# A change to a kernel

A Trainium2 kernel in Tile. Each change is traced through the code before it is run; then its result is given, and at the end why.

## The inputs

From the reference program:

~~~python
kernel_name = 'mk_conv_seq_d2_conv_nhwc256_4ca787'
~~~

The reference program's inputs, by name, type and shape:

~~~text
x: float32 [4, 64, 256, 256]
L0_conv_z: float32 [1, 256, 33]
L0_conv_Xw1: float32 [33, 64]
L0_conv_Xb1: float32 [64]
L0_conv_Xw2: float32 [64, 64]
L0_conv_Xb2: float32 [64]
L0_conv_Xw3: float32 [64, 64]
L0_conv_Xb3: float32 [64]
L0_conv_Xwo: float32 [64, 64]
L0_conv_Xfreq: float32 [1, 64]
L0_conv_Yw1: float32 [33, 64]
L0_conv_Yb1: float32 [64]
L0_conv_Yw2: float32 [64, 64]
L0_conv_Yb2: float32 [64]
L0_conv_Yw3: float32 [64, 64]
L0_conv_Yb3: float32 [64]
L0_conv_Ywo: float32 [64, 64]
L0_conv_Yfreq: float32 [1, 64]
L0_conv_bias: float32 [64]
L1_conv_weights: float32 [64, 256, 256]
L1_conv_gamma: float32 [64]
L1_conv_beta: float32 [64]
~~~

## The kernel

This version passes the check below.

~~~python
import math
from contextlib import ExitStack
import concourse.bass as bass
import concourse.tile as tile
from concourse import bass_isa, mybir
from concourse._compat import with_exitstack
F32 = mybir.dt.float32
AF = mybir.ActivationFunctionType
ALU = mybir.AluOpType
RED = bass_isa.ReduceOp
PSUM = bass.MemoryType.PSUM
DRAM = bass.MemoryType.DRAM
B, C, S = 4, 64, 256
P = 128
EMB = 33
FFT = 2 * S
GW = S + P // 2
COPIES = 4
H = P // 2
BN_EPS = 1e-5
COL = slice(0, 7, 2)
ROW0 = slice(2, 7, 2)
ROW1 = slice(0, 7, 3)
ROUND = 1.5 * 2.0**23
PI2 = 6.283185005
@with_exitstack
def conv_scores_bn_kernel(
    ctx: ExitStack,
    tc: tile.TileContext,
    xT: bass.AP,
    wl: bass.AP,
    zT: bass.AP,
    fw: bass.AP,
    fb: bass.AP,
    decay: bass.AP,
    decay0: bass.AP,
    chan: bass.AP,
    eye: bass.AP,
    out: bass.AP,
):
    nc = tc.nc
    const = ctx.enter_context(tc.tile_pool(name="const", bufs=1))
    dram = ctx.enter_context(tc.tile_pool(name="dram", bufs=1, space=DRAM))
    ld = ctx.enter_context(tc.tile_pool(name="ld", bufs=3))
    wk = ctx.enter_context(tc.tile_pool(name="wk", bufs=2))
    sm = ctx.enter_context(tc.tile_pool(name="sm", bufs=3))
    xts, ws, hs = {}, {}, {}
    def load_xt(c, v, n):
        if not n:
            xts[c, v] = ld.tile([P, 4, S], F32, tag=f"xt{v}", name=f"xt_{c}_{v}", bufs=4)
        part = bass.ts(n, 2)
        nc.sync.dma_start(xts[c, v][:, part], xT[c, v, :, part])
    PARTS = ((0, 0), (1, 0), (0, 1), (1, 1))
    def load_w(c):
        w = ld.tile([P, 10, H], F32, tag="w", name=f"w_{c}", bufs=2)
        nc.sync.dma_start(w, wl[c])
        ws[c] = w
    ctx.enter_context(tc.manual_schedule())
    zT_sb = const.tile([EMB, S], F32, name="zT_sb")
    nc.sync.dma_start(zT_sb, zT)
    fw_sb = const.tile([P, 4, P], F32, name="fw_sb")
    nc.scalar.dma_start(fw_sb[:EMB, 0, :], fw[:EMB, 0, :])
    fb_sb = const.tile([P, 4], F32, name="fb_sb")
    nc.sync.dma_start(fb_sb, fb)
    nc.scalar.dma_start(fw_sb[:, 1:, :], fw[:, 1:, :])
    eps = const.tile([P, 1], F32, name="eps")
    nc.vector.memset(eps, BN_EPS)
    ones = const.tile([P, H], F32, name="ones")
    nc.vector.memset(ones, 1.0)
    each = const.tile([P, 2, P], F32, name="each")
    nc.vector.memset(each[:, 0], -1.0 / (B * S * S))
    nc.vector.memset(each[:, 1], 1.0 / (B * S * S))
    warm = const.tile([P, 1], F32, name="warm")
    nc.scalar.activation(warm, eps, AF.Sin)
    decay0_sb = const.tile([P, 2, S], F32, name="decay0_sb")
    nc.sync.dma_start(decay0_sb, decay0)
    decay_sb = const.tile([P, S], F32, name="decay_sb")
    nc.sync.dma_start(decay_sb, decay)
    for part in PARTS:
        load_xt(0, *part)
    eye_sb = const.tile([P, P], F32, name="eye_sb")
    nc.sync.dma_start(eye_sb, eye)
    chan_sb = const.tile([P, 3, C], F32, name="chan_sb")
    nc.sync.dma_start(chan_sb.rearrange("p a c -> p (a c)"), chan.to_broadcast([P, 3 * C]))
    load_w(0)
    for part in PARTS:
        load_xt(1, *part)
    g_sb = const.tile([P, GW], F32, name="g_sb")
    nc.vector.memset(g_sb[:, S:], 0.0)
    g0_sb = const.tile([P, 2, GW], F32, name="g0_sb")
    nc.vector.memset(g0_sb[:, :, S:], 0.0)
    turns = const.tile([P, 1], F32, name="turns")
    g_dram = dram.tile([COPIES, C, 2, GW], F32, name="g_dram")
    hs[0] = ld.tile([P, 2, GW], F32, tag="toep", name="toep_0")
    with tc.tile_pool(name="fps", bufs=4, space=PSUM) as fps:
        nc.vector.tensor_scalar(turns, fb_sb[:, 3:4], 1.0 / (2.0 * math.pi), None, ALU.mult)
        halves = [zT_sb[:, bass.ts(n, P)] for n in range(2)]
        for layer in range(3):
            for n in range(2):
                rhs = halves[n]
                K = rhs.shape[0]
                ph = fps.tile([P, P], F32, tag="ph", name=f"ph_{layer}_{n}")
                nc.tensor.matmul(ph, lhsT=fw_sb[:K, layer, :], rhs=rhs, start=True, stop=True)
                a = wk.tile([P, P], F32, tag="fa", name=f"fa_{layer}_{n}")
                nc.vector.tensor_scalar(
                    a, ph, fb_sb[:, layer : layer + 1], turns, ALU.add, ALU.mult
                )
                k = wk.tile([P, P], F32, tag="fk", name=f"fk_{layer}_{n}")
                nc.vector.tensor_scalar(k, a, ROUND, None, ALU.add)
                nc.vector.scalar_tensor_tensor(a, k, ROUND, a, ALU.subtract, ALU.subtract)
                h = wk.tile([P, P], F32, tag="fh", name=f"fh_{layer}_{n}", bufs=4)
                nc.scalar.activation(h, a, AF.Sin, scale=-PI2)
                halves[n] = h
        for a in (1, 0):
            ph = fps.tile([P, S], F32, tag="ph0", name=f"ph0_{a}", bufs=3)
            for n in range(2):
                weights = fw_sb[:, 3, a * C : a * C + 1].to_broadcast([P, P])
                nc.tensor.matmul(
                    ph[:, bass.ts(n, P)], lhsT=weights, rhs=halves[n], start=True, stop=True
                )
            nc.vector.tensor_tensor(g0_sb[:, a, :S], ph, decay0_sb[:, a], ALU.mult)
            for n in range(2):
                row = g0_sb[H * n : H * n + 1, a, 32 * n :]
                src = bass.AP(row.tensor, row.offset, [row.ap[0], [1, 32], [1, S]])
                queue = nc.scalar if n else nc.sync
                queue.dma_start(hs[0][bass.ts(n, 32), a, :S], src)
        ph = fps.tile([P, S], F32, tag="ph0", name="ph_out", bufs=3)
        for n in range(2):
            nc.tensor.matmul(
                ph[:, bass.ts(n, P)], lhsT=fw_sb[:, 3, :], rhs=halves[n], start=True, stop=True
            )
        nc.vector.tensor_tensor(g_sb[:, :S], ph, decay_sb, ALU.mult)
        for a in (1, 0):
            nc.vector.tensor_copy(hs[0][H:, a, :S], hs[0][:H, a, :S])
        for n in range(3):
            idle = fps.tile([P, 3, P], F32, tag="idle", name=f"idle_{n}", bufs=1)
            nc.tensor.matmul(idle, lhsT=fw_sb[:, 3, :], rhs=fw_sb[:, 1:, :], start=True, stop=True)
    for a in (1, 0):
        queue = nc.scalar if a else nc.sync
        queue.dma_start(
            g_dram[:, :, a, :].rearrange("n c g -> c n g"),
            g_sb[bass.ts(a, C), None, :].to_broadcast([C, COPIES, GW]),
        )
    gam = const.tile([P, C], F32, name="gam")
    nc.vector.tensor_scalar(gam, chan_sb[:, 1, :], -0.5, None, ALU.mult)
    def load_h(c, n):
        if not n:
            hs[c] = ld.tile([P, 2, GW], F32, tag="toep", name=f"toep_{c}")
        src = bass.AP(
            g_dram.tensor, g_dram.offset + c * 2 * GW + 16 * n,
            [[4 + C * 2 * GW, COPIES], [1, 4], [1, GW + S]],
        )
        rows = hs[c][bass.ts(n, 16)].rearrange("p a r -> p (a r)")
        nc.sync.dma_start(rows[:, : GW + S], src)
    def copy_h(c):
        toep = hs[c]
        nc.scalar.copy(toep[H:, :, :S], toep[:H, :, :S])
    ps = ctx.enter_context(tc.tile_pool(name="ps", bufs=8, space=PSUM))
    st8, zs = {}, {}
    def conv_z(c, m):
        toep = hs[c]
        p1 = [ps.tile([P, 2, S], F32, tag="ps", name=f"p1_{c}_{m}_{u}") for u in range(2)]
        for k in range(2):
            for i in range(4):
                for t in range(4):
                    u, v = t % 2, t // 2
                    rows = bass.ts(u, H)
                    nc.tensor.matmul(
                        p1[u][bass.ts(v, H), k, : S - H * i],
                        lhsT=xts[c, v][rows, i, bass.ts(2 * m + k, H)],
                        rhs=toep[rows, 1, H * i : S], start=(i == 0), stop=(i == 3),
                    )
        return p1
    def copy_z(c, m, p1):
        for u in range(2):
            nc.scalar.copy(zs[c][:, u, bass.ts(m, 2), :], p1[u][:, :, ::-1])
    def conv_x0(c, z, parts=range(2)):
        xt = [xts[c, v] for v in range(2)]
        toep, x0 = hs[c], st8[c][0]
        for m in parts:
            p2 = [ps.tile([P, 2, S], F32, tag="ps", name=f"p2_{c}_{m}_{v}") for v in range(2)]
            for i in range(2):
                for k in range(4):
                    for t in range(4):
                        v, u = t % 2, t // 2
                        rows = bass.ts(v, H)
                        nc.tensor.matmul(
                            p2[v][bass.ts(u, H), i, : S - H * k],
                            lhsT=z[rows, u, k, bass.ts(2 * m + i, H)],
                            rhs=toep[rows, 0, H * k : S], start=(k == 0), stop=(k == 3),
                        )
            for v in range(2):
                part = bass.ts(m, 2)
                nc.vector.scalar_tensor_tensor(
                    x0[:, v, part], xt[v][:, part], chan_sb[:, 0, c : c + 1],
                    p2[v][:, :, ::-1], ALU.mult, ALU.add,
                )
    def begin(c):
        x0 = wk.tile([P, 2, 4, S], F32, tag="x0", name=f"x0_{c}", bufs=5)
        red0 = sm.tile([P, B, 2], F32, tag="red0", name=f"red0_{c}")
        sp = wk.tile([P, B, S], F32, tag="sp", name=f"sp_{c}")
        pr = wk.tile([P, B, S], F32, tag="pr", name=f"pr_{c}")
        rd = wk.tile([P, B, S], F32, tag="rd", name=f"rd_{c}")
        st8[c] = (x0, red0, sp, pr, rd)
    banks = []
    def gram(c, v, weighed=True, between=None):
        xb = st8[c][0].rearrange("p v i (t s) -> p v i t s", s=H)
        gs = [ps.tile([P, 8, H], F32, tag="ps", name=f"g_{c}_{v}_{u}") for u in range(2)]
        for places in (
            ((0, slice(0, 3), slice(0, 5, 2)), (1, slice(1, 4), slice(2, 7, 2))),
            ((2, slice(2, 4), slice(3, 7, 3)), (3, slice(0, 4, 3), slice(0, 4, 3))),
        ):
            for i in range(4):
                for n in range(4):
                    u, h = n % 2, n // 2
                    rows = bass.ts(u, H)
                    m, t, o = places[h]
                    nc.tensor.matmul(
                        gs[u][bass.ts(h, H), o, :],
                        lhsT=xb[rows, v, i, m, :], rhs=xb[rows, v, i, t, :],
                        start=(i == 0), stop=(i == 3),
                    )
                if between and i == 1:
                    between()
                    between = None
        if not weighed:
            banks.extend(gs)
            return
        for u in range(2):
            weigh(c, 2 * v + u, gs[u])
        if c < BY_PE:
            for u in range(2):
                spread(c, 2 * v + u)
    def weigh(c, b, g, rows_last=True):
        _, red0, _, pr, _ = st8[c]
        w = ws[c]
        def products():
            nc.vector.scalar_tensor_tensor(
                pr[:, b].rearrange("p (t s) -> p t s", s=H), g[:, COL, :], 1.0 / math.sqrt(S),
                w[:, 6:10, :], ALU.mult, ALU.mult,
            )
        if not rows_last:
            products()
        for n, part in enumerate((ROW0, ROW1)):
            junk = wk.tile([P, 3, H], F32, tag="junk", name=f"junk_{c}_{b}_{n}")
            nc.vector.scalar_tensor_tensor(
                junk, g[:, part, :], 1.0 / math.sqrt(S), w[:, 3 * n : 3 * n + 3, :],
                ALU.mult, ALU.mult, accum_out=red0[:, b, n : n + 1],
            )
        if rows_last:
            products()
    def spread(c, b):
        _, red0, sp, pr, _ = st8[c]
        for n in range(2):
            part = bass.ts(n, P)
            nc.vector.scalar_tensor_tensor(
                sp[:, b, part], eye_sb, red0[:, b, n : n + 1], pr[:, b, part],
                ALU.mult, ALU.add,
            )
    def all_sum(c):
        _, _, sp, _, rd = st8[c]
        nc.gpsimd.partition_all_reduce(
            rd.rearrange("p b s -> p (b s)"), sp.rearrange("p b s -> p (b s)"), P, RED.add
        )
    def pick_red(c):
        rd = st8[c][4].rearrange("p (v u) s -> p v u s", u=2)
        nc.scalar.copy(rd[H:, :, 0, :], rd[H:, :, 1, :])
    def add_red(c):
        x0, _, _, _, rd = st8[c]
        mom = sm.tile([P, 8], F32, tag="mom", name=f"mom_{c}")
        for v in range(2):
            nc.vector.scalar_tensor_tensor(
                x0[:, v], x0[:, v], 1.0, rd[:, 2 * v, None, :].to_broadcast([P, 4, S]),
                ALU.mult, ALU.add, accum_out=mom[:, v : v + 1],
            )
        nc.gpsimd.partition_all_reduce(mom[:, 2:4], mom[:, 0:2], P, RED.add)
        return mom
    BY_PE = C - 2
    def red_by_pe(c, v, together=True):
        _, red0, _, pr, _ = st8[c]
        rp = ps.tile([P, S], F32, tag="ps", name=f"rp_{c}_{v}")
        def of_rows(u):
            nc.tensor.matmul(
                rp[bass.ts(u, H)], lhsT=ones, rhs=pr[:, 2 * v + u], start=True, stop=False
            )
        def of_columns(u, n):
            nc.tensor.matmul(
                rp[bass.ts(u, H), bass.ts(n, P)],
                lhsT=red0[:, 2 * v + u, n : n + 1].to_broadcast([P, H]),
                rhs=eye_sb, start=False, stop=(n == 1),
            )
        if together:
            for u in range(2):
                of_rows(u)
            for n in range(2):
                for u in range(2):
                    of_columns(u, n)
        else:
            for u in range(2):
                of_rows(u)
                for n in range(2):
                    of_columns(u, n)
        return rp
    def add_red_of(c, v, rp, mom):
        x0 = st8[c][0]
        nc.vector.scalar_tensor_tensor(
            x0[:, v], x0[:, v], 1.0, rp[:, None, :].to_broadcast([P, 4, S]),
            ALU.mult, ALU.add, accum_out=mom[:, v : v + 1],
        )
    def minus_mean(mom):
        nc.scalar.activation(mom[:, 4:5], mom[:, 2:3], AF.Identity, bias=mom[:, 3:4])
        nc.scalar.activation(mom[:, 5:6], mom[:, 4:5], AF.Identity, scale=-1.0 / (B * S * S))
    def squares(c, mom, v):
        sq = wk.tile([P, 4, S], F32, tag="sq", name=f"sq_{c}_{v}", bufs=1)
        nc.scalar.activation(
            sq, st8[c][0][:, v], AF.Square, bias=mom[:, 5:6], accum_out=mom[:, 6 + v : 7 + v]
        )
    def sum_squares(c, mom):
        tot = sm.tile([P, 3], F32, tag="tot", name=f"tot_{c}")
        nc.gpsimd.partition_all_reduce(tot[:, 0:2], mom[:, 6:8], P, RED.add)
        return tot
    def root(c, tot):
        n = 1.0 / (B * S * S)
        nc.scalar.activation(tot[:, 2:3], tot[:, 0:1], AF.Identity, bias=tot[:, 1:2])
        r = sm.tile([P, 1], F32, tag="r", name=f"r_{c}")
        nc.scalar.activation(r, tot[:, 2:3], AF.Sqrt, bias=eps, scale=n)
        v = sm.tile([P, 1], F32, tag="v", name=f"v_{c}")
        nc.scalar.activation(v, tot[:, 2:3], AF.Identity, bias=eps, scale=n)
        return v, r
    def newton(c, v, r):
        nc.vector.reciprocal(r, r)
        u = sm.tile([P, 1], F32, tag="u", name=f"u_{c}")
        nc.vector.tensor_scalar(u, v, r, r, ALU.mult, ALU.mult)
        nc.vector.tensor_scalar(u, u, -3.0, r, ALU.add, ALU.mult)
        return u
    def scale_shift(c, mom, v, r):
        return scale_shift_of(c, mom, newton(c, v, r))
    def scale_shift_of(c, mom, u):
        g = sm.tile([P, 1], F32, tag="g", name=f"g_{c}")
        nc.vector.tensor_scalar(g, u, gam[:, c : c + 1], None, ALU.mult)
        sh = sm.tile([P, 1], F32, tag="sh", name=f"sh_{c}")
        nc.vector.tensor_scalar(
            sh, g, mom[:, 5:6], chan_sb[:, 2, c : c + 1], ALU.mult, ALU.add
        )
        return g, sh
    def finish(c, g, sh, v, n, vector=False, queue=nc.sync):
        part = bass.ts(n, 2)
        o = wk.tile([P, 2, S], F32, tag="o", name=f"o_{c}_{v}_{n}", bufs=8)
        y = st8[c][0][:, v, part]
        if vector:
            nc.vector.tensor_scalar(o, y, g, sh, ALU.mult, ALU.add)
        else:
            nc.scalar.activation(o, y, AF.Identity, bias=sh, scale=g)
        queue.dma_start(out[c, v, n], o)
    N1 = 1.0 / (B * S * S)
    def sum_first(mom):
        nc.gpsimd.partition_all_reduce(mom[:, 2:3], mom[:, 0:1], P, RED.add)
    def first_mean(mom):
        nc.scalar.activation(mom[:, 5:6], mom[:, 2:3], AF.Identity, scale=-2.0 * N1)
    def sum_second(c, mom):
        sums = sm.tile([P, 8], F32, tag="sums", name=f"sums_{c}", bufs=2)
        nc.gpsimd.partition_all_reduce(sums[:, 1:2], mom[:, 1:2], P, RED.add)
        return sums
    def drift(mom, sums):
        d, dd = sums[:, 4:5], sums[:, 5:6]
        nc.vector.tensor_scalar(d, sums[:, 1:2], mom[:, 2:3], N1, ALU.subtract, ALU.mult)
        nc.vector.tensor_scalar(dd, d, d, -BN_EPS, ALU.mult, ALU.add)
    def root_of_rest(c, mom, sums):
        e = sums[:, 6:7]
        nc.scalar.activation(
            mom[:, 5:6], sums[:, 4:5], AF.Identity, bias=mom[:, 5:6], scale=-1.0
        )
        nc.scalar.activation(e, sums[:, 5:6], AF.Identity, scale=-1.0)
        nc.scalar.activation(sums[:, 7:8], sums[:, 2:3], AF.Identity, bias=sums[:, 3:4])
        v = sm.tile([P, 1], F32, tag="v", name=f"v_{c}")
        nc.scalar.activation(v, sums[:, 7:8], AF.Identity, bias=e, scale=N1)
        return square_root(c, v)
    def square_root(c, v):
        r = sm.tile([P, 1], F32, tag="r", name=f"r_{c}")
        nc.scalar.activation(r, v, AF.Sqrt)
        return v, r
    def sum_of(c, name, cols):
        total = ps.tile([P, 1], F32, tag="ps", name=f"{name}_{c}")
        for n, (sign, col) in enumerate(cols):
            nc.tensor.matmul(
                total, lhsT=each[:, sign], rhs=col, start=(n == 0), stop=(n == len(cols) - 1)
            )
        return total
    def last_part(c, rp, mom, n):
        part = bass.ts(n, 2)
        x0 = st8[c][0]
        nc.vector.scalar_tensor_tensor(
            x0[:, 1, part], x0[:, 1, part], 1.0, rp[:, None, :].to_broadcast([P, 2, S]),
            ALU.mult, ALU.add, accum_out=mom[:, n : n + 1],
        )
    def last_squares(c, mom, n):
        part = bass.ts(n, 2)
        sq = wk.tile([P, 4, S], F32, tag="sq", name=f"sq_{c}_1_{n}", bufs=1)
        nc.scalar.activation(
            sq[:, part], st8[c][0][:, 1, part], AF.Square, bias=mom[:, 5:6],
            accum_out=mom[:, 2 + n : 3 + n],
        )
    def last_channels(c):
        p, q, f, e = c - 1, c - 2, c - 3, c - 4
        begin(p)
        copy_h(c)
        conv_x0(p, zs.pop(p))
        load_w(c)
        minus_mean(moms[f])
        squares(f, moms[f], 0)
        squares(f, moms[f], 1)
        tot = sum_squares(f, moms[f])
        fins[e] = (e, *scale_shift(e, moms[e], *scales[e]))
        for n in range(2):
            finish(*fins[e], 0, n)
        begin_z(c)
        copy_z(c, 0, conv_z(c, 0))
        scales[f] = root(f, tot)
        copy_z(c, 1, conv_z(c, 1))
        pick_red(q)
        for n in range(2):
            finish(*fins[e], 1, n)
        fins[f] = (f, *scale_shift(f, moms[f], *scales[f]))
        moms[q] = add_red(q)
        gram(p, 0)
        begin(c)
        minus_mean(moms[q])
        squares(q, moms[q], 0)
        squares(q, moms[q], 1)
        tot = sum_squares(q, moms[q])
        finish(*fins[f], 0, 0)
        conv_x0(c, zs.pop(c))
        mom_p = sm.tile([P, 8], F32, tag="mom", name=f"mom_{p}")
        add_red_of(p, 0, red_by_pe(p, 0), mom_p)
        sum_first(mom_p)
        scales[q] = root(q, tot)
        finish(*fins[f], 0, 1)
        u_q = newton(q, *scales[q])
        first_mean(mom_p)
        squares(p, mom_p, 0)
        for n in range(2):
            finish(*fins[f], 1, n)
        gram(p, 1)
        fins[q] = (q, *scale_shift_of(q, moms[q], u_q))
        gram(c, 0, weighed=False)
        rp = red_by_pe(p, 1)
        for u in range(2):
            weigh(c, u, banks.pop(0))
        add_red_of(p, 1, rp, mom_p)
        sums_p = sum_second(p, mom_p)
        for v in range(2):
            for n in range(2):
                finish(*fins[q], v, n)
        squares(p, mom_p, 1)
        nc.gpsimd.partition_all_reduce(sums_p[:, 2:4], mom_p[:, 6:8], P, RED.add)
        rps = []
        gram(c, 1, weighed=False, between=lambda: rps.append(red_by_pe(c, 0)))
        mom = sm.tile([P, 8], F32, tag="mom", name=f"mom_{c}")
        add_red_of(c, 0, rps[0], mom)
        sum_first(mom)
        drift(mom_p, sums_p)
        scales[p] = root_of_rest(p, mom_p, sums_p)
        first_mean(mom)
        for u in range(2):
            weigh(c, 2 + u, banks.pop(0), rows_last=False)
        none = ps.tile([P, S], F32, tag="ps", name="none")
        for n in range(2):
            nc.tensor.matmul(none[:H], lhsT=ones, rhs=each, start=True, stop=True)
        rp = red_by_pe(c, 1, together=False)
        last = sm.tile([P, 8], F32, tag="last", name=f"last_{c}", bufs=1)
        nc.scalar.copy(last[:, 5:6], mom[:, 5:6])
        squares(c, mom, 0)
        u_p = newton(p, *scales[p])
        for n in range(2):
            last_part(c, rp, last, n)
            last_squares(c, last, n)
        d_c = sum_of(c, "d", [(0, mom[:, 0:1]), (1, last[:, 0:1]), (1, last[:, 1:2])])
        s_c = sum_of(c, "s", [(1, mom[:, 6:7]), (1, last[:, 2:3]), (1, last[:, 3:4])])
        fins[p] = (p, *scale_shift_of(p, mom_p, u_p))
        finish(*fins[p], 0, 0, vector=True)
        d, dd = last[:, 6:7], last[:, 7:8]
        nc.vector.tensor_scalar(d, d_c, 1.0, None, ALU.mult)
        nc.vector.tensor_scalar(dd, d, d, -BN_EPS, ALU.mult, ALU.add)
        v_c = sm.tile([P, 1], F32, tag="v", name=f"v_{c}")
        nc.vector.tensor_scalar(v_c, s_c, dd, None, ALU.subtract)
        nc.vector.tensor_scalar(mom[:, 5:6], mom[:, 5:6], d, None, ALU.subtract)
        finish(*fins[p], 0, 1)
        scales[c] = square_root(c, v_c)
        fins[c] = (c, *scale_shift(c, mom, *scales[c]))
        for n in range(2):
            finish(*fins[p], 1, n)
        finish(*fins[c], 0, 0, vector=True)
        finish(*fins[c], 1, 0)
        finish(*fins[c], 0, 1, vector=True)
        finish(*fins[c], 1, 1, queue=nc.scalar)
    for n in range(4):
        load_h(1, n)
    for part in PARTS:
        load_xt(2, *part)
    def begin_z(c):
        zs[c] = wk.tile([P, 2, 4, S], F32, tag="z", name=f"z_{c}")
    begin_z(0)
    for u in range(2):
        copy_z(0, u, conv_z(0, u))
    moms, scales, fins = {}, {}, {}
    def parts_of(c, place):
        e, f = c - 4, c - 3
        parts = [[(e, 0, 1)], [(e, 1, 0)], [(e, 1, 1)], [(f, 0, 0)], []]
        if c >= C - 4:
            parts[4] = [(f, 0, 1)]
        if c == C - 3:
            parts[0] = []
            parts[4] += [(f, 1, 0), (f, 1, 1)]
        for i, v, n in parts[place]:
            if i >= 0:
                finish(*fins[i], v, n)
    for c in range(C - 2):
        p, q, f = c - 1, c - 2, c - 3
        begin(c)
        copy_h(c + 1)
        parts_of(c, 0)
        if c + 2 < C and c:
            load_xt(c + 2, 1, 1)
        load_h(c + 2, 0)
        conv_x0(c, zs.pop(c))
        if q >= 0:
            minus_mean(moms[q])
            squares(q, moms[q], 0)
        parts_of(c, 1)
        if c + 3 < C:
            load_xt(c + 3, 0, 0)
        load_h(c + 2, 1)
        if q >= 0:
            squares(q, moms[q], 1)
            tot = sum_squares(q, moms[q])
        if f >= 0:
            fins[f] = (f, *scale_shift(f, moms.pop(f), *scales.pop(f)))
        begin_z(c + 1)
        copy_z(c + 1, 0, conv_z(c + 1, 0))
        parts_of(c, 2)
        load_h(c + 2, 2)
        if c + 3 < C:
            load_xt(c + 3, 1, 0)
        load_w(c + 1)
        load_h(c + 2, 3)
        copy_z(c + 1, 1, conv_z(c + 1, 1))
        if p >= 0:
            pick_red(p)
        parts_of(c, 3)
        if c + 3 < C:
            load_xt(c + 3, 0, 1)
        if q >= 0:
            scales[q] = root(q, tot)
        parts_of(c, 4)
        gram(c, 0)
        if p >= 0:
            moms[p] = add_red(p)
        gram(c, 1)
        if c < BY_PE:
            all_sum(c)
    last_channels(C - 1)
def kernel(**inputs):
    import numpy as np
    import concourse.bacc as bacc
    from concourse.bass_utils import run_bass_kernel_spmd
    a = {k: np.asarray(v) for k, v in inputs.items()}
    t = np.linspace(0.0, 1.0, S).astype(np.float32)
    low, high = math.log(0.01) / 1.5, math.log(0.01) / 0.3
    deltas = np.abs(np.linspace(low, high, C)).astype(np.float32)
    dec = np.exp(-(deltas[:, None] * t[None])).astype(np.float32)
    decay = np.concatenate([dec, dec / np.float32(FFT)], 0)
    fw = np.zeros((P, 4, P), np.float32)
    fb = np.zeros((P, 4), np.float32)
    for i, n in enumerate("XY"):
        lo, hi = i * C, (i + 1) * C
        fw[:EMB, 0, lo:hi] = a[f"L0_conv_{n}w1"]
        fw[lo:hi, 1, lo:hi] = a[f"L0_conv_{n}w2"]
        fw[lo:hi, 2, lo:hi] = a[f"L0_conv_{n}w3"]
        fw[lo:hi, 3, lo:hi] = a[f"L0_conv_{n}wo"]
        for j, b in enumerate(("b1", "b2", "b3")):
            fb[lo:hi, j] = a[f"L0_conv_{n}{b}"]
        fb[lo:hi, 3] = a[f"L0_conv_{n}freq"][0]
    xo = a["x"].reshape(2, 2, C, S, 4, H)
    w = a["L1_conv_weights"].reshape(C, 4, H, 4, H).transpose(0, 1, 3, 2, 4)
    wt = w.transpose(0, 2, 1, 4, 3)
    wl = np.zeros((C, 2, H, 10, H), np.float32)
    for h, blocks in enumerate((
        [w[:, 0, 1], w[:, 0, 2], None, None, w[:, 2, 2], w[:, 2, 3],
         wt[:, 0, 0], wt[:, 0, 1], wt[:, 0, 2], wt[:, 2, 3]],
        [None, w[:, 1, 2], w[:, 1, 3], w[:, 3, 0], w[:, 3, 3], None,
         wt[:, 3, 0], wt[:, 1, 1], wt[:, 1, 2], wt[:, 1, 3]],
    )):
        for n, block in enumerate(blocks):
            if block is not None:
                wl[:, h, :, n] = block
    wl = wl.reshape(C, P, 10, H)
    arrays = {
        "xT": xo.transpose(2, 1, 0, 5, 4, 3).reshape(C, 2, P, 4, S),
        "wl": wl,
        "zT": a["L0_conv_z"][0, ::-1].T,
        "fw": fw,
        "fb": fb,
        "decay": decay[:, ::-1],
        "decay0": np.broadcast_to(decay[::C, ::-1], (P, 2, S)),
        "chan": np.concatenate(
            [a["L0_conv_bias"], a["L1_conv_gamma"], a["L1_conv_beta"]]
        )[None],
        "eye": np.eye(P, dtype=np.float32),
    }
    arrays = {f"in_{k}": np.ascontiguousarray(v) for k, v in arrays.items()}
    nc = bacc.Bacc("TRN2", target_bir_lowering=False, num_devices=1)
    args = [
        nc.dram_tensor(k, v.shape, mybir.dt.from_np(v.dtype), kind="ExternalInput").ap()
        for k, v in arrays.items()
    ]
    o = nc.dram_tensor("out", (C, 2, 2, P, 2, S), F32, kind="ExternalOutput").ap()
    with tile.TileContext(nc) as tc:
        conv_scores_bn_kernel(tc, *args, o)
    r = run_bass_kernel_spmd(nc, [arrays], core_ids=[0])
    y = r.results[0]["out"].reshape(C, 2, 2, 2, H, 2, S)
    return np.ascontiguousarray(y.transpose(3, 1, 0, 6, 2, 5, 4).reshape(B, C, S, S))
~~~

## The check

Each version is built for the chip and then run in the instruction-level simulator with its race detector on. The run must end, and the outputs must be finite and agree with the reference within bounds. A version can fail by a data race, a semaphore race, a deadlock, NaN or inf, wrong values, a read of memory that it has not written, or a refusal by the build. The simulator fills memory that was never written with NaN and refuses most reads of bytes that still belong to an earlier tile. Tile gives a tile its slot at its first write; tiles of one tag take their slots in the order in which the code first writes them, while other ready work may be reordered; a deadlock over slots is found when the kernel is built.

## Change 1, to the kernel above

~~~diff
--- before.py
+++ after.py
@@ -29,7 +29,7 @@
     tc: tile.TileContext,
     xT: bass.AP,
     wl: bass.AP,
-    zT: bass.AP,
+    zw: bass.AP,
     fw: bass.AP,
     fb: bass.AP,
     decay: bass.AP,
@@ -56,20 +56,18 @@
         nc.sync.dma_start(w, wl[c])
         ws[c] = w
     ctx.enter_context(tc.manual_schedule())
-    zT_sb = const.tile([EMB, S], F32, name="zT_sb")
-    nc.sync.dma_start(zT_sb, zT)
-    fw_sb = const.tile([P, 4, P], F32, name="fw_sb")
-    nc.scalar.dma_start(fw_sb[:EMB, 0, :], fw[:EMB, 0, :])
+    zw_sb = const.tile([P, P + S], F32, name="zw_sb")
+    nc.sync.dma_start(zw_sb[:EMB], zw[:EMB])
     fb_sb = const.tile([P, 4], F32, name="fb_sb")
-    nc.sync.dma_start(fb_sb, fb)
-    nc.scalar.dma_start(fw_sb[:, 1:, :], fw[:, 1:, :])
+    nc.scalar.dma_start(fb_sb, fb)
+    fw_sb = const.tile([P, 3, P], F32, name="fw_sb")
+    nc.scalar.dma_start(fw_sb, fw)
     eps = const.tile([P, 1], F32, name="eps")
     nc.vector.memset(eps, BN_EPS)
     ones = const.tile([P, H], F32, name="ones")
     nc.vector.memset(ones, 1.0)
-    each = const.tile([P, 2, P], F32, name="each")
-    nc.vector.memset(each[:, 0], -1.0 / (B * S * S))
-    nc.vector.memset(each[:, 1], 1.0 / (B * S * S))
+    each = const.tile([P, P], F32, name="each")
+    nc.vector.memset(each, 1.0 / (B * S * S))
     warm = const.tile([P, 1], F32, name="warm")
     nc.scalar.activation(warm, eps, AF.Sin)
     decay0_sb = const.tile([P, 2, S], F32, name="decay0_sb")
@@ -94,13 +92,13 @@
     hs[0] = ld.tile([P, 2, GW], F32, tag="toep", name="toep_0")
     with tc.tile_pool(name="fps", bufs=4, space=PSUM) as fps:
         nc.vector.tensor_scalar(turns, fb_sb[:, 3:4], 1.0 / (2.0 * math.pi), None, ALU.mult)
-        halves = [zT_sb[:, bass.ts(n, P)] for n in range(2)]
+        halves = [zw_sb[:EMB, bass.ts(1 + n, P)] for n in range(2)]
         for layer in range(3):
             for n in range(2):
                 rhs = halves[n]
-                K = rhs.shape[0]
+                weights = fw_sb[:, layer - 1, :] if layer else zw_sb[:EMB, :P]
                 ph = fps.tile([P, P], F32, tag="ph", name=f"ph_{layer}_{n}")
-                nc.tensor.matmul(ph, lhsT=fw_sb[:K, layer, :], rhs=rhs, start=True, stop=True)
+                nc.tensor.matmul(ph, lhsT=weights, rhs=rhs, start=True, stop=True)
                 a = wk.tile([P, P], F32, tag="fa", name=f"fa_{layer}_{n}")
                 nc.vector.tensor_scalar(
                     a, ph, fb_sb[:, layer : layer + 1], turns, ALU.add, ALU.mult
@@ -114,7 +112,7 @@
         for a in (1, 0):
             ph = fps.tile([P, S], F32, tag="ph0", name=f"ph0_{a}", bufs=3)
             for n in range(2):
-                weights = fw_sb[:, 3, a * C : a * C + 1].to_broadcast([P, P])
+                weights = fw_sb[:, 2, a * C : a * C + 1].to_broadcast([P, P])
                 nc.tensor.matmul(
                     ph[:, bass.ts(n, P)], lhsT=weights, rhs=halves[n], start=True, stop=True
                 )
@@ -127,14 +125,14 @@
         ph = fps.tile([P, S], F32, tag="ph0", name="ph_out", bufs=3)
         for n in range(2):
             nc.tensor.matmul(
-                ph[:, bass.ts(n, P)], lhsT=fw_sb[:, 3, :], rhs=halves[n], start=True, stop=True
+                ph[:, bass.ts(n, P)], lhsT=fw_sb[:, 2, :], rhs=halves[n], start=True, stop=True
             )
         nc.vector.tensor_tensor(g_sb[:, :S], ph, decay_sb, ALU.mult)
         for a in (1, 0):
             nc.vector.tensor_copy(hs[0][H:, a, :S], hs[0][:H, a, :S])
-        for n in range(3):
+        for n in range(2):
             idle = fps.tile([P, 3, P], F32, tag="idle", name=f"idle_{n}", bufs=1)
-            nc.tensor.matmul(idle, lhsT=fw_sb[:, 3, :], rhs=fw_sb[:, 1:, :], start=True, stop=True)
+            nc.tensor.matmul(idle, lhsT=fw_sb[:, 2, :], rhs=fw_sb, start=True, stop=True)
     for a in (1, 0):
         queue = nc.scalar if a else nc.sync
         queue.dma_start(
@@ -175,8 +173,10 @@
         for u in range(2):
             nc.scalar.copy(zs[c][:, u, bass.ts(m, 2), :], p1[u][:, :, ::-1])
     def conv_x0(c, z, parts=range(2)):
-        xt = [xts[c, v] for v in range(2)]
-        toep, x0 = hs[c], st8[c][0]
+        toep = hs[c]
+        if not c:
+            first_x0(z)
+            return
         for m in parts:
             p2 = [ps.tile([P, 2, S], F32, tag="ps", name=f"p2_{c}_{m}_{v}") for v in range(2)]
             for i in range(2):
@@ -189,12 +189,35 @@
                             lhsT=z[rows, u, k, bass.ts(2 * m + i, H)],
                             rhs=toep[rows, 0, H * k : S], start=(k == 0), stop=(k == 3),
                         )
-            for v in range(2):
-                part = bass.ts(m, 2)
-                nc.vector.scalar_tensor_tensor(
-                    x0[:, v, part], xt[v][:, part], chan_sb[:, 0, c : c + 1],
-                    p2[v][:, :, ::-1], ALU.mult, ALU.add,
-                )
+            add_bias(c, m, p2)
+    def add_bias(c, m, p2):
+        for v in range(2):
+            part = bass.ts(m, 2)
+            nc.vector.scalar_tensor_tensor(
+                st8[c][0][:, v, part], xts[c, v][:, part], chan_sb[:, 0, c : c + 1],
+                p2[v][:, :, ::-1], ALU.mult, ALU.add,
+            )
+    def first_x0(z):
+        toep = hs[0]
+        p2 = [
+            [ps.tile([P, 2, S], F32, tag="ps", name=f"p2_0_{m}_{v}") for v in range(2)]
+            for m in range(2)
+        ]
+        for half in range(2):
+            for m in range(2):
+                for i in range(2):
+                    for k in range(2 * half, 2 * half + 2):
+                        for t in range(4):
+                            v, u = t % 2, t // 2
+                            rows = bass.ts(v, H)
+                            nc.tensor.matmul(
+                                p2[m][v][bass.ts(u, H), i, : S - H * k],
+                                lhsT=z[rows, u, k, bass.ts(2 * m + i, H)],
+                                rhs=toep[rows, 0, H * k : S],
+                                start=(i == 0 and k == 0), stop=(i == 1 and k == 3),
+                            )
+                if half:
+                    add_bias(0, m, p2[m])
     def begin(c):
         x0 = wk.tile([P, 2, 4, S], F32, tag="x0", name=f"x0_{c}", bufs=5)
         red0 = sm.tile([P, B, 2], F32, tag="red0", name=f"red0_{c}")
@@ -203,7 +226,7 @@
         rd = wk.tile([P, B, S], F32, tag="rd", name=f"rd_{c}")
         st8[c] = (x0, red0, sp, pr, rd)
     banks = []
-    def gram(c, v, weighed=True, between=None):
+    def gram(c, v, weighed=True):
         xb = st8[c][0].rearrange("p v i (t s) -> p v i t s", s=H)
         gs = [ps.tile([P, 8, H], F32, tag="ps", name=f"g_{c}_{v}_{u}") for u in range(2)]
         for places in (
@@ -220,9 +243,6 @@
                         lhsT=xb[rows, v, i, m, :], rhs=xb[rows, v, i, t, :],
                         start=(i == 0), stop=(i == 3),
                     )
-                if between and i == 1:
-                    between()
-                    between = None
         if not weighed:
             banks.extend(gs)
             return
@@ -257,14 +277,16 @@
                 sp[:, b, part], eye_sb, red0[:, b, n : n + 1], pr[:, b, part],
                 ALU.mult, ALU.add,
             )
-    def all_sum(c):
+    def all_sum(c, part=slice(0, B)):
         _, _, sp, _, rd = st8[c]
         nc.gpsimd.partition_all_reduce(
-            rd.rearrange("p b s -> p (b s)"), sp.rearrange("p b s -> p (b s)"), P, RED.add
-        )
-    def pick_red(c):
+            rd[:, part].rearrange("p b s -> p (b s)"), sp[:, part].rearrange("p b s -> p (b s)"),
+            P, RED.add,
+        )
+    def pick_red(c, v=None):
         rd = st8[c][4].rearrange("p (v u) s -> p v u s", u=2)
-        nc.scalar.copy(rd[H:, :, 0, :], rd[H:, :, 1, :])
+        pairs = slice(0, 2) if v is None else v
+        nc.scalar.copy(rd[H:, pairs, 0, :], rd[H:, pairs, 1, :])
     def add_red(c):
         x0, _, _, _, rd = st8[c]
         mom = sm.tile([P, 8], F32, tag="mom", name=f"mom_{c}")
@@ -335,12 +357,12 @@
         return u
     def scale_shift(c, mom, v, r):
         return scale_shift_of(c, mom, newton(c, v, r))
-    def scale_shift_of(c, mom, u):
+    def scale_shift_of(c, mom, u, m=5):
         g = sm.tile([P, 1], F32, tag="g", name=f"g_{c}")
         nc.vector.tensor_scalar(g, u, gam[:, c : c + 1], None, ALU.mult)
         sh = sm.tile([P, 1], F32, tag="sh", name=f"sh_{c}")
         nc.vector.tensor_scalar(
-            sh, g, mom[:, 5:6], chan_sb[:, 2, c : c + 1], ALU.mult, ALU.add
+            sh, g, mom[:, m : m + 1], chan_sb[:, 2, c : c + 1], ALU.mult, ALU.add
         )
         return g, sh
     def finish(c, g, sh, v, n, vector=False, queue=nc.sync):
@@ -381,118 +403,124 @@
         return v, r
     def sum_of(c, name, cols):
         total = ps.tile([P, 1], F32, tag="ps", name=f"{name}_{c}")
-        for n, (sign, col) in enumerate(cols):
+        for n, col in enumerate(cols):
             nc.tensor.matmul(
-                total, lhsT=each[:, sign], rhs=col, start=(n == 0), stop=(n == len(cols) - 1)
+                total, lhsT=each, rhs=col, start=(n == 0), stop=(n == len(cols) - 1)
             )
         return total
-    def last_part(c, rp, mom, n):
+    def idle():
+        none = ps.tile([P, P], F32, tag="ps", name="none")
+        for n in range(2):
+            nc.tensor.matmul(none, lhsT=each, rhs=each, start=True, stop=True)
+    def last_part(c, rp, mom, last, n):
         part = bass.ts(n, 2)
         x0 = st8[c][0]
         nc.vector.scalar_tensor_tensor(
-            x0[:, 1, part], x0[:, 1, part], 1.0, rp[:, None, :].to_broadcast([P, 2, S]),
-            ALU.mult, ALU.add, accum_out=mom[:, n : n + 1],
-        )
-    def last_squares(c, mom, n):
-        part = bass.ts(n, 2)
-        sq = wk.tile([P, 4, S], F32, tag="sq", name=f"sq_{c}_1_{n}", bufs=1)
-        nc.scalar.activation(
-            sq[:, part], st8[c][0][:, 1, part], AF.Square, bias=mom[:, 5:6],
-            accum_out=mom[:, 2 + n : 3 + n],
+            x0[:, 1, part], x0[:, 1, part], mom[:, 5:6], rp[:, None, :].to_broadcast([P, 2, S]),
+            ALU.add, ALU.add, accum_out=last[:, n : n + 1],
+        )
+    def last_squares(c, last):
+        sq = wk.tile([P, 4, S], F32, tag="sq", name=f"sq_{c}_1", bufs=1)
+        y = st8[c][0][:, 1]
+        nc.scalar.activation(sq[:, :2], y[:, :2], AF.Square, accum_out=last[:, 2:3])
+        nc.vector.scalar_tensor_tensor(
+            sq[:, 2:], y[:, 2:], 1.0, y[:, 2:], ALU.mult, ALU.mult, accum_out=last[:, 3:4],
         )
     def last_channels(c):
         p, q, f, e = c - 1, c - 2, c - 3, c - 4
         begin(p)
-        copy_h(c)
+        minus_mean(moms[f])
+        pick_red(q, 0)
+        squares(f, moms[f], 0)
         conv_x0(p, zs.pop(p))
         load_w(c)
-        minus_mean(moms[f])
-        squares(f, moms[f], 0)
-        squares(f, moms[f], 1)
-        tot = sum_squares(f, moms[f])
-        fins[e] = (e, *scale_shift(e, moms[e], *scales[e]))
-        for n in range(2):
-            finish(*fins[e], 0, n)
         begin_z(c)
         copy_z(c, 0, conv_z(c, 0))
-        scales[f] = root(f, tot)
+        squares(f, moms[f], 1)
+        tot_f = sum_squares(f, moms[f])
         copy_z(c, 1, conv_z(c, 1))
-        pick_red(q)
+        mom_q = sm.tile([P, 8], F32, tag="mom", name=f"mom_{q}")
+        add_red_of(q, 0, st8[q][4][:, 0], mom_q)
+        fins[e] = (e, *scale_shift(e, moms[e], *scales[e]))
+        pick_red(q, 1)
+        scales[f] = root(f, tot_f)
+        add_red_of(q, 1, st8[q][4][:, 2], mom_q)
+        nc.gpsimd.partition_all_reduce(mom_q[:, 2:4], mom_q[:, 0:2], P, RED.add)
+        for n in range(2):
+            finish(*fins[e], 0, n)
+        minus_mean(mom_q)
         for n in range(2):
             finish(*fins[e], 1, n)
+        squares(q, mom_q, 0)
+        gram(p, 0)
         fins[f] = (f, *scale_shift(f, moms[f], *scales[f]))
-        moms[q] = add_red(q)
-        gram(p, 0)
+        finish(*fins[f], 0, 0)
+        squares(q, mom_q, 1)
+        tot_q = sum_squares(q, mom_q)
+        gram(p, 1)
+        finish(*fins[f], 0, 1)
+        scales[q] = root(q, tot_q)
+        for n in range(2):
+            finish(*fins[f], 1, n)
         begin(c)
-        minus_mean(moms[q])
-        squares(q, moms[q], 0)
-        squares(q, moms[q], 1)
-        tot = sum_squares(q, moms[q])
-        finish(*fins[f], 0, 0)
         conv_x0(c, zs.pop(c))
         mom_p = sm.tile([P, 8], F32, tag="mom", name=f"mom_{p}")
-        add_red_of(p, 0, red_by_pe(p, 0), mom_p)
+        rps = [red_by_pe(p, v) for v in range(2)]
+        add_red_of(p, 0, rps[0], mom_p)
         sum_first(mom_p)
-        scales[q] = root(q, tot)
-        finish(*fins[f], 0, 1)
-        u_q = newton(q, *scales[q])
         first_mean(mom_p)
-        squares(p, mom_p, 0)
-        for n in range(2):
-            finish(*fins[f], 1, n)
-        gram(p, 1)
-        fins[q] = (q, *scale_shift_of(q, moms[q], u_q))
+        add_red_of(p, 1, rps[1], mom_p)
+        sums_p = sum_second(p, mom_p)
+        for v in range(2):
+            squares(p, mom_p, v)
+        nc.gpsimd.partition_all_reduce(sums_p[:, 2:4], mom_p[:, 6:8], P, RED.add)
+        fins[q] = (q, *scale_shift(q, mom_q, *scales[q]))
+        for n in range(2):
+            finish(*fins[q], 0, n)
         gram(c, 0, weighed=False)
-        rp = red_by_pe(p, 1)
         for u in range(2):
             weigh(c, u, banks.pop(0))
-        add_red_of(p, 1, rp, mom_p)
-        sums_p = sum_second(p, mom_p)
-        for v in range(2):
-            for n in range(2):
-                finish(*fins[q], v, n)
-        squares(p, mom_p, 1)
-        nc.gpsimd.partition_all_reduce(sums_p[:, 2:4], mom_p[:, 6:8], P, RED.add)
-        rps = []
-        gram(c, 1, weighed=False, between=lambda: rps.append(red_by_pe(c, 0)))
-        mom = sm.tile([P, 8], F32, tag="mom", name=f"mom_{c}")
-        add_red_of(c, 0, rps[0], mom)
-        sum_first(mom)
         drift(mom_p, sums_p)
         scales[p] = root_of_rest(p, mom_p, sums_p)
+        for n in range(2):
+            finish(*fins[q], 1, n)
+        gram(c, 1, weighed=False)
+        idle()
+        mom = sm.tile([P, 8], F32, tag="mom", name=f"mom_{c}")
+        rp = red_by_pe(c, 0)
+        weigh(c, 2, banks.pop(0), rows_last=False)
+        add_red_of(c, 0, rp, mom)
+        sum_first(mom)
         first_mean(mom)
-        for u in range(2):
-            weigh(c, 2 + u, banks.pop(0), rows_last=False)
-        none = ps.tile([P, S], F32, tag="ps", name="none")
-        for n in range(2):
-            nc.tensor.matmul(none[:H], lhsT=ones, rhs=each, start=True, stop=True)
+        weigh(c, 3, banks.pop(0), rows_last=False)
         rp = red_by_pe(c, 1, together=False)
-        last = sm.tile([P, 8], F32, tag="last", name=f"last_{c}", bufs=1)
-        nc.scalar.copy(last[:, 5:6], mom[:, 5:6])
         squares(c, mom, 0)
         u_p = newton(p, *scales[p])
-        for n in range(2):
-            last_part(c, rp, last, n)
-            last_squares(c, last, n)
-        d_c = sum_of(c, "d", [(0, mom[:, 0:1]), (1, last[:, 0:1]), (1, last[:, 1:2])])
-        s_c = sum_of(c, "s", [(1, mom[:, 6:7]), (1, last[:, 2:3]), (1, last[:, 3:4])])
+        last = sm.tile([P, 8], F32, tag="last", name=f"last_{c}", bufs=1)
+        for n in range(2):
+            last_part(c, rp, mom, last, n)
+        last_squares(c, last)
         fins[p] = (p, *scale_shift_of(p, mom_p, u_p))
+        d_c = sum_of(c, "d", [last[:, n : n + 1] for n in range(2)])
+        s_c = sum_of(c, "s", [mom[:, 6:7], last[:, 3:4], last[:, 2:3]])
         finish(*fins[p], 0, 0, vector=True)
-        d, dd = last[:, 6:7], last[:, 7:8]
-        nc.vector.tensor_scalar(d, d_c, 1.0, None, ALU.mult)
+        finish(*fins[p], 0, 1)
+        d, dd, m = last[:, 4:5], last[:, 5:6], last[:, 6:7]
+        nc.vector.tensor_scalar(d, d_c, -1.0, None, ALU.mult)
         nc.vector.tensor_scalar(dd, d, d, -BN_EPS, ALU.mult, ALU.add)
         v_c = sm.tile([P, 1], F32, tag="v", name=f"v_{c}")
         nc.vector.tensor_scalar(v_c, s_c, dd, None, ALU.subtract)
-        nc.vector.tensor_scalar(mom[:, 5:6], mom[:, 5:6], d, None, ALU.subtract)
-        finish(*fins[p], 0, 1)
+        nc.vector.tensor_scalar(m, d, mom[:, 5:6], None, ALU.add)
         scales[c] = square_root(c, v_c)
-        fins[c] = (c, *scale_shift(c, mom, *scales[c]))
-        for n in range(2):
-            finish(*fins[p], 1, n)
-        finish(*fins[c], 0, 0, vector=True)
-        finish(*fins[c], 1, 0)
-        finish(*fins[c], 0, 1, vector=True)
-        finish(*fins[c], 1, 1, queue=nc.scalar)
+        finish(*fins[p], 1, 0)
+        g, sh = scale_shift_of(c, last, newton(c, *scales[c]), 6)
+        sh1 = last[:, 7:8]
+        nc.scalar.activation(sh1, g, AF.Identity, scale=d, bias=chan_sb[:, 2, c : c + 1])
+        finish(c, g, sh, 0, 0, vector=True)
+        finish(c, g, sh1, 1, 0)
+        finish(*fins[p], 1, 1, vector=True)
+        finish(c, g, sh, 0, 1, vector=True)
+        finish(c, g, sh1, 1, 1, queue=nc.scalar)
     for n in range(4):
         load_h(1, n)
     for part in PARTS:
@@ -551,13 +579,16 @@
             load_xt(c + 3, 0, 1)
         if q >= 0:
             scales[q] = root(q, tot)
+        if c == C - 3:
+            copy_h(c + 2)
         parts_of(c, 4)
         gram(c, 0)
+        if c == C - 3:
+            all_sum(c, slice(0, 2))
         if p >= 0:
             moms[p] = add_red(p)
         gram(c, 1)
-        if c < BY_PE:
-            all_sum(c)
+        all_sum(c, slice(2 if c == C - 3 else 0, B))
     last_channels(C - 1)
 def kernel(**inputs):
     import numpy as np
@@ -569,14 +600,16 @@
     deltas = np.abs(np.linspace(low, high, C)).astype(np.float32)
     dec = np.exp(-(deltas[:, None] * t[None])).astype(np.float32)
     decay = np.concatenate([dec, dec / np.float32(FFT)], 0)
-    fw = np.zeros((P, 4, P), np.float32)
+    zw = np.zeros((P, P + S), np.float32)
+    zw[:EMB, P:] = a["L0_conv_z"][0, ::-1].T
+    fw = np.zeros((P, 3, P), np.float32)
     fb = np.zeros((P, 4), np.float32)
     for i, n in enumerate("XY"):
         lo, hi = i * C, (i + 1) * C
-        fw[:EMB, 0, lo:hi] = a[f"L0_conv_{n}w1"]
-        fw[lo:hi, 1, lo:hi] = a[f"L0_conv_{n}w2"]
-        fw[lo:hi, 2, lo:hi] = a[f"L0_conv_{n}w3"]
-        fw[lo:hi, 3, lo:hi] = a[f"L0_conv_{n}wo"]
+        zw[:EMB, lo:hi] = a[f"L0_conv_{n}w1"]
+        fw[lo:hi, 0, lo:hi] = a[f"L0_conv_{n}w2"]
+        fw[lo:hi, 1, lo:hi] = a[f"L0_conv_{n}w3"]
+        fw[lo:hi, 2, lo:hi] = a[f"L0_conv_{n}wo"]
         for j, b in enumerate(("b1", "b2", "b3")):
             fb[lo:hi, j] = a[f"L0_conv_{n}{b}"]
         fb[lo:hi, 3] = a[f"L0_conv_{n}freq"][0]
@@ -597,7 +630,7 @@
     arrays = {
         "xT": xo.transpose(2, 1, 0, 5, 4, 3).reshape(C, 2, P, 4, S),
         "wl": wl,
-        "zT": a["L0_conv_z"][0, ::-1].T,
+        "zw": zw,
         "fw": fw,
         "fb": fb,
         "decay": decay[:, ::-1],
~~~

### Trace

**1. Hunks in order.**
- Arguments: `zT` becomes `zw`. `zw_sb` is [128,384] with 33 rows loaded, `fw_sb` shrinks to 3 blocks, `fb` moves to the scalar queue, and `each` becomes [128,128].
- Filter net: weights come from `zw_sb` or `fw_sb[:, layer - 1]`, the output layer index is 2, and there are two idle matmuls.
- `conv_x0`: channel 0 goes to `first_x0` (four `ps` banks, new start flags); `add_bias` is split out.
- `gram` loses `between`. `all_sum` and `pick_red` take parts. `scale_shift_of` takes a column.
- `sum_of`, `idle`, `last_part` and `last_squares` are rewritten, and `last_channels` is reordered.
- Main loop: `copy_h(c + 2)` and a split `all_sum` at c=61. Host: packing of `zw` and `fw`.

**2. Filter inputs.** Does any matmul read the unloaded rows 33..127 of `zw_sb`? Layer 0 uses `zw_sb[:EMB, :P]` against `zw_sb[:EMB, bass.ts(1 + n, P)]`, columns 128..255 and 256..383, all in the 33 loaded rows. The host puts w1 in columns 0..127 and z in 128..383. Layers 1 and 2 use `fw_sb` blocks 0 and 1 (w2, w3), and the output layer uses block 2 (wo). The `arrays` order xT, wl, zw, fw matches the signature. `zw_sb` (1536 B) plus `fw_sb` (1536 B) equals the old 1024 + 2048, and `each` shrinks by 512 B.

**3. `first_x0` start flags.** Each `p2` tile is 2·256·4 = 2048 B, one bank. For half 0, m 0, i 0, k 0, the four t values hit (v,u) = (0,0), (1,0), (0,1), (1,1), each with `start` true. Is it a fault that i=1 never starts? The Trainium skill's PSUM page says a `first_mm` matmul clears the bits of the whole 2 KiB bank over the quadrants it writes, and that a later matmul without it overwrites where the bit is clear. The start at (i0,k0) on partitions 0..63 therefore clears columns 256..511 there too; u=1 does the same for 64..127.

Then i0,k1 adds over columns 0..191. i1,k0 finds clear bits and overwrites all of 256..511; i1,k1 adds. Half 1 adds k=2 (128 columns) and k=3 (64 columns) with no start. A start at i=1 would have done no good, and none is there. The sums are right.

**4. `first_x0` banks and slots.** Row tile v writes only bank `p2[m][v]`, so no two row tiles share a bank. First writes come in the order (0,0), (0,1), (1,0), (1,1), the creation order. Four banks follow the four `p1` banks in a pool of eight. `add_bias(0, 0, ...)` runs after m=0's last k=3 matmul, while the TensorE goes on in the m=1 banks. No matmul on the i=0 columns has `stop` true; the PSUM page gives `last_mm` no observable effect on hardware, so on the chip nothing is lost.

**5. `all_sum` at c=61.** 61 < BY_PE = 62, so `gram(61,0)` spreads b=0,1 before `all_sum(c, slice(0, 2))`, and `gram(61,1)` spreads 2,3 before `slice(2, B)`. `pick_red(q, 0)` copies b=1 to b=0 in the upper half, and `pick_red(q, 1)` copies b=3 to b=2. `add_red_of` reads `[:, 0]` and `[:, 2]` after the matching copy. Channels 62 and 63 never read `sp` or `rd`.

**6. `copy_h(63)`.** It now runs in trip 61. Are all 64 source rows written? `load_h(c + 2, n)` for n=0..3 precedes it in the same trip. `conv_z(63)` follows in `last_channels`, and `copy_h(62)` is at the head of trip 61.

**7. Rotating tags in the tail (c=63, p=62, q=61, f=60, e=59).**
- `mom`, three slots: `mom_61` takes 58's, done in trip 61. `mom_62` takes 59's, last read by `scale_shift(e, ...)`. `mom_63` takes 60's, read by `scale_shift(f, ...)` earlier.
- `r` and `v`: 62 follows 59, and 63 follows 60; both Newton steps are earlier.
- `g` and `sh`: `g_62` comes after all four `finish` of e, `g_63` after those of f.
- `x0`, five slots: 62 follows 57 and 63 follows 58, whose last `finish` calls are in trip 61.
- `w_63` follows `w_61`, used by `weigh` in trip 61.

No release lies later in the code than the write that needs it.

**8. PSUM in the tail.** The two `rp` for p are read by the following `add_red_of` calls. Around `gram(c, 1)`: two gram banks, `none`, `rp`, a second `rp`, then two totals, seven even if none were freed. `banks.pop(0)` is weighed as b=0,1 then 2,3, and each `red_by_pe` follows the `weigh` calls of its pair. `none` is written twice with `start` and never read.

**9. Arithmetic of channel 63.** mom[5] = −2·N1·S0 = −mean0. `last_part` makes y = x + rp − mean0 with the sum in `last`. Then d_c = N1·(S1 − (N/2)·mean0) = mean − mean0, so dropping the `mom[:, 0:1]` term is correct. s_c = N1·(Σ(x−mean0)² + Σy²), so v_c = s_c − d² + eps. With d = −d_c, m = d + mom[5] = −mean.

Half v=0 uses sh = g·m + beta. Half v=1 already holds y, so it needs g·(y + mean0 − mean) + beta, and sh1 = g·d + beta. The signs agree. `finish` uses `sh` for v=0 and `sh1` for v=1.

**10. Bytes of `last` and `sq`.** Columns 0,1 sums, 2,3 squares, 4 d, 5 dd, 6 m, 7 sh1: none shared. ScalarE writes `sq[:, :2]` and VectorE `sq[:, 2:]`, disjoint. Both read y after `last_part` of their half, tracked by Tile. `last_part` has one PSUM tensor input and an SBUF pointer scalar, all from partition 0.

**11. Channel 62.** `squares(p, mom_p, v)` uses −mean0 before `root_of_rest` rewrites mom[5]; `drift` reads sums[1] and mom[2], both reduced earlier. `fins[p]` uses the rewritten mean.

**12. Weighing.** No fault was found. The riskiest new access is the i=1 group in `first_x0` with no start of its own; `start=(i == 0 and k == 0)` closes it because that start clears the whole bank before i=1 writes. What remains is unknown behaviour in the builder. The forecast is a pass.

Verdict before the run: it passes the check (chance of passing: 86 in 100).

### Result

The version passed the check. It also gave the right result on a Trainium2 chip.

## Why change 1 passed

A near version read memory that it had not written, or went out of bounds:

~~~text
RuntimeError: Attempt to read data for sbuf tensor toep_63_18434 (id: 1911) accessed memory that's potentially conflicting with
  - toep_60_17537 (line 146, id: 1818)
~~~

From that version to this one:

~~~diff
--- before.py
+++ after.py
@@ -580,4 +580,6 @@
         if q >= 0:
             scales[q] = root(q, tot)
+        if c == C - 3:
+            copy_h(c + 2)
         parts_of(c, 4)
         gram(c, 0)
~~~

Each Toeplitz tile is filled in two parts. The four `load_h(c, n)` calls write `hs[c][bass.ts(n, 16)]`, partitions 0 to 63 only, and for every channel after 0 the sole writer of partitions 64 to 127 is `copy_h`, through `toep[H:, :, :S]`.

The change deletes `copy_h(c)` from the head of `last_channels`, where c is 63. The main loop's `copy_h(c + 1)` reaches 62 at most. So the new `if c == C - 3: copy_h(c + 2)` is the only writer of channel 63's upper half. It follows all four `load_h(c + 2, n)` calls of trip 61 and precedes `conv_z(c, 0)` in `last_channels`.

The near version differs by exactly those two lines. Tag `toep` has three slots, so `toep_63` takes the slot of `toep_60`. With no copy, the upper half still holds channel 60's bytes, and the message names that pair: a read of `toep_63_18434` against `toep_60_17537`. It does not name the reading instruction. Likely it is a `conv_z(63)` matmul with u = 1, whose `rhs=toep[rows, 1, H * i : S]` starts at partition 64.

The deciding rule, no read of bytes that still belong to an earlier tile, comes from the check and the message. What the near version gives on a chip was not run; by the code the copy is missing there too.

The trace in hindsight. Step 6 decided it: all 64 source rows of `toep_63` are loaded before `copy_h(63)`, and "`conv_z(63)` follows in `last_channels`". It did not say that the old `copy_h(c)` was removed (step 1 has only "reordered") or that the new call is the only writer of partitions 64 to 127. Step 7's slot list leaves out tag `toep`, where 63 takes 60's slot.

Step 12 named the i=1 group of `first_x0` as the riskiest access; that argument is sound, but the near version broke at the copy. The pass and the chip run settle the doubt left there, "unknown behaviour in the builder".

To carry over. When a change moves the call that fills half of a rotating tile, list for the last channel who writes each partition range after the tile takes its slot and before the first read, since the loads here fill only the lower half.
